# Attention stage: PSUM banks for the transposed weights, and the order of value bias, normalisation, transposes and output matmuls

A Trainium2 kernel in raw Bass, reviewed for correctness before it was run.

## The reference

~~~python
import numpy as np
import jax
import jax.numpy as jnp
def _softmax(x, axis=-1):
    return jax.nn.softmax(x, axis=axis)
def _gelu(x):
    return jax.nn.gelu(x, approximate=True)
def _silu(x):
    return jax.nn.silu(x)
def _sigmoid(x):
    return jax.nn.sigmoid(x)
def _layernorm(x, axis=-1, eps=1e-05):
    m = jnp.mean(x, axis=axis, keepdims=True)
    v = jnp.var(x, axis=axis, keepdims=True)
    return (x - m) / jnp.sqrt(v + eps)
def _scatter_add(tgt, idx, src, axis=0):
    return tgt.at[idx].add(src)
def _segment_sum(src, seg, n):
    return jax.ops.segment_sum(src, seg, n)
kernel_name = 'mk_audio_tower_d1_tok_audfeat256_r4_7dd29d'
def setup_inputs(seed: int=0):
    np.random.seed(seed)
    _w = jnp.asarray
    def _rec_inputs():
        import jax
        import jax.numpy as jnp
        _rk = jax.random.key(seed)
        x = -5.07413e-05 + 0.999912 * jax.random.normal(jax.random.fold_in(_rk, 1), (16, 256, 64), jnp.float32)
        return x
    x = _rec_inputs()
    def _L0_tok_setup():
        import jax, jax.numpy as jnp
        from jax import lax
        import numpy as np
        B, T, C, K, STRIDE = (16, 4000, 64, 5, 2)
        EPS = 0.001
        key = jax.random.key(seed)
        k0, k1, k2, k3 = jax.random.split(key, 4)
        x = jax.random.normal(k0, (B, T, C), dtype=jnp.float32)
        w = jax.random.normal(k1, (K, 1, C), dtype=jnp.float32) * 0.1
        b = jax.random.normal(k2, (C,), dtype=jnp.float32) * 0.01
        gamma = jnp.ones((C,), dtype=jnp.float32)
        beta = jnp.zeros((C,), dtype=jnp.float32)
        alpha = jnp.full((C,), 0.25, dtype=jnp.float32) + 0.01 * jax.random.normal(k3, (C,), dtype=jnp.float32)
        return {'x': x, 'w': w, 'b': b, 'gamma': gamma, 'beta': beta, 'alpha': alpha}
    _L0_tok_all = _L0_tok_setup()
    _L0_tok_in = {k: v for k, v in _L0_tok_all.items() if k in ('w', 'b', 'gamma', 'beta', 'alpha')}
    del _L0_tok_all
    def _L0_attn_setup():
        import jax, jax.numpy as jnp
        import numpy as np
        D_MODEL = 64
        N_HEAD = 8
        def _l1_scores(q, k):
            scale = 1.0 / np.sqrt(q.shape[-1]).astype(np.float32)
            q_sbhw = q.transpose(1, 0, 2, 3)
            def one_query(qs):
                return -jnp.sum(jnp.abs(qs[:, None, :, :] - k), axis=-1) * scale
            s = jax.lax.map(one_query, q_sbhw)
            return s.transpose(1, 0, 2, 3)
        key = jax.random.key(seed)
        ks = jax.random.split(key, 3)
        b, t = (4, 250)
        x = jax.random.normal(ks[0], (b, t, D_MODEL), jnp.float32)
        wqv_w = 0.005 * jax.random.normal(ks[1], (3 * N_HEAD * D_MODEL, D_MODEL), jnp.float32)
        wqv_b = jnp.zeros((3 * N_HEAD * D_MODEL,), jnp.float32)
        wk = 0.005 * jnp.ones((N_HEAD, D_MODEL), jnp.float32)
        fanin_w = 0.005 * jax.random.normal(ks[2], (D_MODEL, D_MODEL), jnp.float32)
        fanin_b = jnp.zeros((D_MODEL,), jnp.float32)
        return dict(x=x, wqv_w=wqv_w, wqv_b=wqv_b, wk=wk, fanin_w=fanin_w, fanin_b=fanin_b)
    _L0_attn_all = _L0_attn_setup()
    _L0_attn_in = {k: v for k, v in _L0_attn_all.items() if k in ('wqv_w', 'wqv_b', 'wk', 'fanin_w', 'fanin_b')}
    del _L0_attn_all
    def _L0_ffn_setup():
        import jax, jax.numpy as jnp
        import numpy as np
        E, D, H, TOP_K = (6, 64, 64, 2)
        ROUTER_H = D // 2
        key = jax.random.key(seed)
        ks = jax.random.split(key, 12)
        s = 1.0 / np.sqrt(D)
        sh = 1.0 / np.sqrt(H)
        sr = 1.0 / np.sqrt(ROUTER_H)
        return {'features': jax.random.normal(ks[0], (8, 1024, D), dtype=jnp.float32), 'router_w1': jax.random.uniform(ks[1], (D, ROUTER_H), jnp.float32, -s, s), 'router_b1': jnp.zeros((ROUTER_H,), jnp.float32), 'router_w2': jax.random.uniform(ks[2], (ROUTER_H, E), jnp.float32, -sr, sr), 'router_b2': jnp.zeros((E,), jnp.float32), 'expert_w1': jax.random.uniform(ks[3], (E, D, H), jnp.float32, -s, s), 'expert_b1': jnp.zeros((E, H), jnp.float32), 'expert_w2': jax.random.uniform(ks[4], (E, H, H), jnp.float32, -sh, sh), 'expert_b2': jnp.zeros((E, H), jnp.float32), 'expert_w3': jax.random.uniform(ks[5], (E, H, D), jnp.float32, -sh, sh), 'expert_b3': jnp.zeros((E, D), jnp.float32)}
    _L0_ffn_all = _L0_ffn_setup()
    _L0_ffn_in = {k: v for k, v in _L0_ffn_all.items() if k in ('router_w1', 'router_b1', 'router_w2', 'router_b2', 'expert_w1', 'expert_b1', 'expert_w2', 'expert_b2', 'expert_w3', 'expert_b3')}
    del _L0_ffn_all
    return {'x': x, 'L0_tok_w': _L0_tok_in['w'], 'L0_tok_b': _L0_tok_in['b'], 'L0_tok_gamma': _L0_tok_in['gamma'], 'L0_tok_beta': _L0_tok_in['beta'], 'L0_tok_alpha': _L0_tok_in['alpha'], 'L0_attn_wqv_w': _L0_attn_in['wqv_w'], 'L0_attn_wqv_b': _L0_attn_in['wqv_b'], 'L0_attn_wk': _L0_attn_in['wk'], 'L0_attn_fanin_w': _L0_attn_in['fanin_w'], 'L0_attn_fanin_b': _L0_attn_in['fanin_b'], 'L0_ffn_router_w1': _L0_ffn_in['router_w1'], 'L0_ffn_router_b1': _L0_ffn_in['router_b1'], 'L0_ffn_router_w2': _L0_ffn_in['router_w2'], 'L0_ffn_router_b2': _L0_ffn_in['router_b2'], 'L0_ffn_expert_w1': _L0_ffn_in['expert_w1'], 'L0_ffn_expert_b1': _L0_ffn_in['expert_b1'], 'L0_ffn_expert_w2': _L0_ffn_in['expert_w2'], 'L0_ffn_expert_b2': _L0_ffn_in['expert_b2'], 'L0_ffn_expert_w3': _L0_ffn_in['expert_w3'], 'L0_ffn_expert_b3': _L0_ffn_in['expert_b3']}
def reference(x, L0_tok_w, L0_tok_b, L0_tok_gamma, L0_tok_beta, L0_tok_alpha, L0_attn_wqv_w, L0_attn_wqv_b, L0_attn_wk, L0_attn_fanin_w, L0_attn_fanin_b, L0_ffn_router_w1, L0_ffn_router_b1, L0_ffn_router_w2, L0_ffn_router_b2, L0_ffn_expert_w1, L0_ffn_expert_b1, L0_ffn_expert_w2, L0_ffn_expert_b2, L0_ffn_expert_w3, L0_ffn_expert_b3):
    import jax
    import jax.numpy as jnp
    def _L0_tok_ref(x, w, b, gamma, beta, alpha):
        import jax, jax.numpy as jnp
        from jax import lax
        import numpy as np
        B, T, C, K, STRIDE = (16, 4000, 64, 5, 2)
        EPS = 0.001
        y = lax.conv_general_dilated(x, w, window_strides=(STRIDE,), padding='SAME', dimension_numbers=('NWC', 'WIO', 'NWC'), feature_group_count=C) + b
        mean = jnp.mean(y, axis=(1, 2), keepdims=True)
        var = jnp.var(y, axis=(1, 2), keepdims=True)
        yn = (y - mean) * lax.rsqrt(var + EPS) * gamma + beta
        return jnp.where(yn > 0, yn, alpha * yn)
    def _L0_attn_ref(x, wqv_w, wqv_b, wk, fanin_w, fanin_b):
        import jax, jax.numpy as jnp
        import numpy as np
        D_MODEL = 64
        N_HEAD = 8
        def _l1_scores(q, k):
            scale = 1.0 / np.sqrt(q.shape[-1]).astype(np.float32)
            q_sbhw = q.transpose(1, 0, 2, 3)
            def one_query(qs):
                return -jnp.sum(jnp.abs(qs[:, None, :, :] - k), axis=-1) * scale
            s = jax.lax.map(one_query, q_sbhw)
            return s.transpose(1, 0, 2, 3)
        b, t, d = x.shape
        h = N_HEAD
        v = (x @ wqv_w.T + wqv_b).reshape(b, t, 3 * h, d)
        q, vf, vb = (v[:, :, :h], v[:, :, h:2 * h], v[:, :, 2 * h:])
        k = x[:, :, None, :] * wk[None, None]
        a = _l1_scores(q, k)
        a = jnp.concatenate([a, jnp.zeros((b, 1, t, h), a.dtype)], axis=1)
        a = jax.nn.softmax(a, axis=1)[:, :t]
        bf = jnp.einsum('bsdh,bshw->bdhw', a, vf)
        bb = jnp.einsum('bdsh,bshw->bdhw', a, vb)
        o = (bf + bb).sum(axis=2).reshape(b, t, d)
        y = o * jax.nn.sigmoid(1.702 * o)
        y = y @ fanin_w.T + fanin_b
        return x + y
    def _L0_ffn_ref(features, router_w1, router_b1, router_w2, router_b2, expert_w1, expert_b1, expert_w2, expert_b2, expert_w3, expert_b3):
        import jax, jax.numpy as jnp
        import numpy as np
        E, D, H, TOP_K = (6, 64, 64, 2)
        ROUTER_H = D // 2
        rh = jax.nn.relu(features @ router_w1 + router_b1)
        expert_logits = jax.nn.softmax(rh @ router_w2 + router_b2, axis=-1)
        top_w, top_i = jax.lax.top_k(expert_logits, TOP_K)
        routing_weights = jax.nn.softmax(top_w, axis=-1)
        h1 = jax.nn.relu(jnp.einsum('bsd,edh->bseh', features, expert_w1) + expert_b1)
        h2 = jax.nn.relu(jnp.einsum('bseh,ehf->bsef', h1, expert_w2) + expert_b2)
        expert_out = jnp.einsum('bsef,efo->bseo', h2, expert_w3) + expert_b3
        sel = jnp.take_along_axis(expert_out, top_i[:, :, :, None], axis=2)
        combined = jnp.sum(sel * routing_weights[..., None], axis=2)
        return combined
    h = _L0_tok_ref(x, L0_tok_w, L0_tok_b, L0_tok_gamma, L0_tok_beta, L0_tok_alpha)
    h = h + _L0_attn_ref(_layernorm(h, axis=-1), L0_attn_wqv_w, L0_attn_wqv_b, L0_attn_wk, L0_attn_fanin_w, L0_attn_fanin_b)
    h = h + _L0_ffn_ref(_layernorm(h, axis=-1), L0_ffn_router_w1, L0_ffn_router_b1, L0_ffn_router_w2, L0_ffn_router_b2, L0_ffn_expert_w1, L0_ffn_expert_b1, L0_ffn_expert_w2, L0_ffn_expert_b2, L0_ffn_expert_w3, L0_ffn_expert_b3)
    return h
_drawn_inputs = setup_inputs
def setup_inputs(seed=0):
    import zlib
    import numpy as np
    out = dict(_drawn_inputs(seed))
    spreads = {'L0_tok_gamma': (1.0, 0.2),
     'L0_tok_beta': (0.0, 0.1),
     'L0_attn_wqv_b': (0.0, 0.8),
     'L0_attn_wk': (0.004999999888241291, 0.6),
     'L0_attn_fanin_b': (0.0, 0.1),
     'L0_ffn_router_b1': (0.0, 0.329),
     'L0_ffn_router_b2': (0.0, 0.1),
     'L0_ffn_expert_b1': (0.0, 0.8),
     'L0_ffn_expert_b2': (0.0, 0.472),
     'L0_ffn_expert_b3': (0.0, 0.1)}
    factors = {'L0_tok_alpha': 3.797, 'L0_attn_wqv_w': 8.0, 'L0_attn_fanin_w': 8.0}
    for name, (base, spread) in spreads.items():
        noise = np.random.default_rng([zlib.crc32(name.encode()), seed]).standard_normal(out[name].shape)
        drawn = base * np.exp(spread * noise) if base else spread * noise
        out[name] = jnp.asarray(drawn.astype(out[name].dtype))
    for name, factor in factors.items():
        out[name] = (out[name] * factor).astype(out[name].dtype)
    return out
~~~

## The kernel before

This version passed the check below.

Parts that the change does not touch are left out, as marked.

~~~python
from contextlib import ExitStack
import concourse.bass as bass
from concourse import mybir
F32 = mybir.dt.float32
BF16 = mybir.dt.bfloat16
ALU = mybir.AluOpType
ACT = mybir.ActivationFunctionType
AX = mybir.AxisListType
NB, T_IN, C = 16, 256, 64
TAPS = 5
T = T_IN // 2
NH = 8
P = 128
BG = 2
NG = NB // BG
GC = BG * T
TQ = 4
NJ = 32 // 2
HEADS_PER_BANK = 512 // GC
NE, RH = 6, 32
TINY = 1e-30
CONV_EPS, LN_EPS = 1e-3, 1e-5
X_ROWS = T_IN + 4
LOAD_G = 2
GH = NG // 2
EARLY = (slice(0, BG), slice(BG, NB))
LATE = (slice(0, NB - BG), slice(NB - BG, NB))
PARTS = 3
PART_ROWS = (0, 64, 96)
CK = PARTS * BG * NE
COLS = {}
for _names in ([("ident", P), ("conv_w", TAPS), ("wk", NH), ("bq", NH), ("wq", 4 * 2 * C),
# ... lines 33 to 41 left out
    else:
        NCOLS = _at
ROWS = {}
_at = 0
for _name, _n in [("conv_b", NB // 2 * C), ("gamma", C), ("beta", C), ("alpha", C), ("fan_b", C),
                  ("rb2", NE), ("lower", NE * NE), ("bv", 2 * NH * C)]:
    ROWS[_name] = (_at, _at + _n)
    _at += _n
NROWS = _at
def build(nc, x_t, cols, cols2, rows, out):
    with ExitStack() as ctx:
        def sb(name, shape):
            return ctx.enter_context(nc.sbuf_tensor(name, shape, F32))
        def sem(name):
            return ctx.enter_context(nc.semaphore(name))
# ... lines 57 to 60 left out
        pick_b = ctx.enter_context(nc.sbuf_tensor("pick_b", [P, NE * P], BF16))
        part_b = ctx.enter_context(nc.sbuf_tensor("part_b", [P, NB * NE], BF16))
        cwT_b = ctx.enter_context(nc.sbuf_tensor("cwT_b", [P, NG, T], BF16))
# ... lines 64 to 72 left out
        XT = sb("XT", [P, NB, T])
# ... lines 74 to 77 left out
        abs_wk = sb("abs_wk", [P, NH])
        sgn_wk = sb("sgn_wk", [P, NH])
        inv_wk = sb("inv_wk", [P, NH])
        wk8 = sb("wk8", [P, NH])
        sum_wq = sb("sum_wq", [P, P])
        sum_bq = sb("sum_bq", [P, P])
        sum_b = sb("sum_b", [P, 1])
        sum_q = sb("sum_q", [P, 4])
        half_sgn = sb("half_sgn", [P, 4, C])
        rest = sb("rest", [P, GC])
        opening = ctx.enter_context(nc.sbuf_tensor("opening", [P, GC], BF16))
        head_row = ctx.enter_context(nc.sbuf_tensor("head_row", [P, NH, P], BF16))
        hot = sb("hot", [P, NH, 62])
        window = sb("window", [P, 2, NH, 32])
        qn = sb("qn", [P, NH, BG, T])
        D = sb("D", [P, 2, TQ, NH * GC])
        V = sb("V", [P, BG, 2, NH * C])
        A = sb("A", [P, NH, BG, T])
        AT = sb("AT", [P, NH, BG, T])
        den = sb("den", [P, NH, BG])
        den1 = sb("den1", [P, NH, BG])
        rden = sb("rden", [P, NH, BG])
        OT = sb("OT", [P, NG, T])
        ps = ctx.enter_context(nc.psum_tensor("ps", [P, 8, 512], F32))
        R = ps[:, 0:4, :].rearrange("p k (h n) -> p (k h) n", n=GC)
        def cst(name):
            k, a, b = COLS[name]
            return const[k][:, a:b]
        QV_AT = COLS["wq"][1]
        BV_AT = ROWS["bv"][0]
        XT_BANK, XT_BANKS = (6, 4), 4
        FAN_BANK, X2T_BANK, RH_BANK, CWT_BANK = (4, 7), (6, 7), (4, 7), (4, 7)
        def conv_psum(n):
            return ps[:, 4, 0:BG * C] if n == 0 else ps[:, 0:2, :].rearrange("p k n -> p (k n)")[:, 0:(NB - BG) * C]
        def late_psum(n, banks):
            k = banks[n]
            return ps[:, k, 0:BG * C] if n else ps[:, k:k + 2, :].rearrange("p k n -> p (k n)")[:, 0:(NB - BG) * C]
        def rw(name):
            a, b = ROWS[name]
            return row[:, a:b]
        def size(b):
            return b.stop - b.start
        def groups(b):
            return range(b.start // BG, b.stop // BG)
        def gsl(b):
            return slice(b.start // BG, b.stop // BG)
        def unit(n):
            return slice(n * GH, (n + 1) * GH)
        def halves(b):
            m = b.start + (size(b) + 1) // 2
            return slice(b.start, m), slice(m, b.stop)
        def flat(ap):
            return ap.rearrange("p a b -> p (a b)")
        ident = cst("ident")
        wq = cst("wq").rearrange("p (m n) -> p m n", m=4)
        wv = cst("wv")
        xc_flat = flat(xc[:])
        X2T = xc_flat[:, 0:NG * T].rearrange("p (g t) -> p g t", g=NG)
        rhT = xc_flat[:, NG * T:2 * NG * T].rearrange("p (g t) -> p g t", g=NG)
        xn_flat = xn2x[:].rearrange("p b i c -> p (b i c)")
        cwT = xn_flat[:, 0:NG * T].rearrange("p (g t) -> p g t", g=NG)
# ... lines 139 to 171 left out
        opening_ready = sem("opening_ready")
        vp_ready, v_ready = sem("vp_ready"), sem("v_ready")
        win_ready = sem("win_ready")
        dve_half, act_half = sem("dve_half"), sem("act_half")
        half_free = sem("half_free")
        e_ready = sem("e_ready")
        norm_step = sem("norm_step")
        a_ready = sem("a_ready")
        tp_ready, at_ready = sem("tp_ready"), sem("at_ready")
        o_done, o_saved = sem("o_done"), sem("o_saved")
        gate_ready, y_ready, fan_done = pair("gate_ready"), pair("y_ready"), pair("fan_done")
# ... lines 183 to 192 left out
        NHALF = NJ
        STEPS = NJ // 2
        BANKS = 4
        ACT_PIECES = ((0, 1), (2, 1), (3, 1))
        PIECES = [(g, b) for g in range(TQ) for b in range(BG)]
        UNITS = [(n, e) for n in range(2) for e in range(NE)]
# ... lines 199 to 212 left out
        def _(pool):
# ... lines 214 to 218 left out
            def root(n, turn):
                b = (EARLY, EARLY, LATE)[turn - 1][n]
                pool.wait_ge(var_ready[n], turn)
                nc.gpsimd.tensor_tensor(small[:, 5, b], small[:, 1, b], minus_half[:, b],
                                        ALU.pow).then_inc(root_ready[n], 1)
            def residual(part):
                if part == 0:
                    for n in range(2):
# ... lines 227 to 229 left out
                else:
                    nc.gpsimd.tensor_tensor(base[:], base[:], rw("fan_b").unsqueeze(1).to_broadcast([P, NB, C]),
                                            ALU.add).then_inc(base_ready, 1)
            def split_opening(G):
                pool.wait_ge(win_ready, G * NHALF + 2)
# ... lines 235 to 257 left out
            def copy_x(G, last):
                pool.wait_ge(vp_ready, G * BG + BG)
                pool.wait_ge(qsum_psum, G + 1)
                copy = nc.gpsimd.tensor_copy(flat(x_now[:]), flat(XT[:])[:, bass.ds(G * GC, GC)])
# ... lines 262 to 295 left out
        def relu_piece(engine, G, J, half, g, b):
# ... lines 297 to 299 left out
            if engine is nc.scalar:
                return nc.scalar.activation(dst, qn[:, :, b, :], ACT.Relu, bias=minus_x)
            return nc.vector.tensor_scalar(dst, qn[:, :, b, :], minus_x, 0.0, ALU.add, ALU.max)
        @block.scalar
        def _(act):
# ... lines 305 to 341 left out
            def save_cwt(n):
                g = gsl(LATE[n])
                act.wait_ge(cwt_psum[n], 1)
                src = late_psum(n, CWT_BANK)[0:CK, :]
                nc.scalar.activation(flat(cwT_b[0:CK, g, :]), src, ACT.Copy).then_inc(cwt_ready[n], 1)
                nc.scalar.activation(flat(cwT[0:CK, g, :]), src, ACT.Copy).then_inc(cwt_ready[n], 1)
            def pieces(G, J, halves=(0, 1)):
                for half in halves:
                    act.wait_ge(half_free, G * NHALF + J * 2 + (half + 1))
                    for g, b in ACT_PIECES:
                        piece = relu_piece(nc.scalar, G, J, half, g, b)
                    piece.then_inc(act_half, 1)
            def first_opening(G, bank):
                act.wait_ge(qsum_psum, G + 1)
                nc.scalar.activation(opening[:], ps[:, bank, 0:GC], ACT.Identity, bias=sum_b[:]).then_inc(first_part, 1)
            def attention(G, last=False):
                act.wait_ge(half_free, G * NHALF + (NHALF + 2))
                for k in range(BANKS):
                    for hd in range(HEADS_PER_BANK * k, HEADS_PER_BANK * (k + 1)):
                        for b in range(BG):
                            e = nc.scalar.activation(
                                A[:, hd, b, :], R[:, hd, b * T:(b + 1) * T], ACT.Exp, scale=-0.25,
                                bias=flat(neg_xw[:])[:, bass.ds(G * (BG * NH) + (b * NH + hd), 1)],
                                accum_out=den[:, hd, b:b + 1])
                    e.then_inc(e_ready, 1)
                if not last:
                    first_opening(G + 1, 0)
                for k in range(BANKS):
                    act.wait_ge(tp_ready, G * BANKS + (k + 1))
                    nc.scalar.activation(AT[:, 2 * k:2 * k + 2, :, :],
                                         ps[:, 4 + k % 2, :].rearrange("p (h b t) -> p h b t", h=2, b=BG),
                                         ACT.Copy).then_inc(at_ready, 1)
            act.wait_ge(const_loaded, 16)
            act.wait_ge(rows_ready, 1)
            for at in PART_ROWS:
                nc.scalar.activation(head_row[at:at + 32, :, :],
                                     ident[at:at + 32, at:at + NH].unsqueeze(2).to_broadcast([32, NH, P]),
                                     ACT.Copy).then_inc(rows_ready, 1)
            square(0, 1)
            positive(0)
            square(0, 2)
            act.wait_ge(conv_done[1], 1)
            nc.scalar.activation(flat(h[:, EARLY[1], :]), conv_psum(1), ACT.Copy).then_inc(conv_saved, 1)
            save_xt(0, (0,))
            square(1, 1)
            act.wait_ge(sum_b_ready, 1)
            first_opening(0, 3)
            nc.scalar.activation(small[:, 7, 0:1], ones[:, 0:1], ACT.Exp)
            act.wait_ge(neg_x_ready[0], 2)
            act.wait_ge(q_ready, 2)
            for k in range(NHALF):
                pieces(0, k // 2, (k % 2,))
                if k == 3:
                    positive(1)
                if k == 7:
                    square(1, 2)
                if k == 13:
                    save_xt(1, (0, 1))
                if k == 14:
                    save_xt(1, (2, 3))
            act.wait_ge(xw_ready[0], 1)
# ... lines 403 to 455 left out
        def _(dve):
# ... lines 457 to 471 left out
            def conv_sum(n):
                dve.wait_ge(conv_done[0] if n == 0 else conv_saved, 1)
                sum_c(conv_source(n), EARLY[n]).then_inc(sum_in[n], 1)
            def conv_centre(n):
# ... lines 476 to 482 left out
            def conv_variance(n):
                b = EARLY[n]
                dve.wait_ge(sum_out[n], 2)
                nc.vector.tensor_scalar(small[:, 1, b], ps[:, 2, NB + b.start:NB + b.stop], 1.0 / (T * C), CONV_EPS,
                                        ALU.mult, ALU.add).then_inc(var_ready[n], 1)
            def affine(n, part):
                b = EARLY[n]
                if part == 0:
                    dve.wait_ge(root_ready[n], 1)
                    step(nc.vector.tensor_tensor(h[:, b, :], over_b(rw("gamma"), b), over_c(5, b), ALU.mult))
                if part == 1:
                    step(nc.vector.tensor_tensor(tmp[:, b, :], tmp[:, b, :], h[:, b, :], ALU.mult))
                if part == 2:
                    nc.vector.tensor_tensor(tmp[:, b, :], tmp[:, b, :], over_b(rw("beta"), b),
                                            ALU.add).then_inc(yn_ready[n], 1)
                    dve.wait_ge(yn_ready[n], 1)
            def prelu(n, part):
                b = EARLY[n]
                if part == 0:
                    step(nc.vector.scalar_tensor_tensor(out=h[:, b, :], in0=tmp[:, b, :], scalar=0.0,
                                                        in1=over_b(rw("alpha"), b), op0=ALU.min, op1=ALU.mult))
                else:
                    dve.wait_ge(pos_ready[n], 1)
                    step(nc.vector.tensor_tensor(h[:, b, :], h[:, b, :], tmp2[:, b, :], ALU.add))
            def norm_mean(b):
                step(sum_c(h[:, b, :], b))
                step(nc.vector.tensor_scalar(small[:, 4, b], small[:, 0, b], 1.0 / C, None, ALU.mult))
            def norm_centre(n, b):
                nc.vector.tensor_tensor(tmp[:, b, :], h[:, b, :], over_c(4, b), ALU.subtract).then_inc(centred[n], 1)
            def norm_variance(n, turn):
# ... lines 513 to 515 left out
                nc.vector.tensor_scalar(small[:, 1, b], small[:, 0, b], 1.0 / C, LN_EPS,
                                        ALU.mult, ALU.add).then_inc(var_ready[n], 1)
            def norm_scale(n, i):
                b = EARLY[n]
                dve.wait_ge(root_ready[n], 2)
                nc.vector.tensor_tensor(xn2x[:, b, i, :], tmp[:, b, :], over_c(5, b), ALU.mult).then_inc(xn_ready[n], 1)
            def negate_x(n):
                for b in (EARLY[0],) if n == 0 else halves(EARLY[1]):
                    dve.wait_ge(xt_ready[n], (1, XT_BANKS)[n] if b.stop in (BG, NB) else 2)
                    for parity in range(2):
                        rows = slice(C * parity, C * parity + C)
                        src = XT[rows, b, :].rearrange("p b (g j i) -> p i b j g", g=TQ, i=2)[:, parity, :, :, :]
                        nc.vector.tensor_scalar(neg_x[rows, b, :, :], src, -1.0, None,
                                                ALU.mult).then_inc(neg_x_ready[n], 1)
            def save_xw(n):
                b = EARLY[n]
                dve.wait_ge(xw_psum[n], 1)
                nc.vector.tensor_copy(flat(neg_xw[:, b, :]), ps[:, 4, 0:size(b) * NH]).then_inc(xw_ready[n], 1)
            def save_q(G):
                for turn in range(2):
                    dve.wait_ge(qp_ready, G * 2 + (turn + 1))
                    for bank in range(2):
                        for k in range(2):
                            hd = 4 * bank + 2 * turn + k
                            ins = nc.vector.tensor_scalar(
                                qn[:, hd, :, :],
                                ps[:, 4 + 2 * turn + bank, k * GC:(k + 1) * GC].rearrange("p (b t) -> p b t", b=BG),
                                cst("bq")[:, hd:hd + 1], inv_wk[:, hd:hd + 1], ALU.add, ALU.mult)
                    ins.then_inc(q_ready, 1)
            def pieces(G, J, halves=(0, 1)):
                for half in halves:
                    dve.wait_ge(half_free, G * NHALF + J * 2 + (half + 1))
                    for g, b in PIECES:
                        if (g, b) not in ACT_PIECES:
                            piece = relu_piece(nc.vector, G, J, half, g, b)
                    piece.then_inc(dve_half, 1)
            def subtract_first(G, bank):
                dve.wait_ge(first_part, G + 1)
                for to in (rest, opening):
                    ins = nc.vector.scalar_tensor_tensor(out=to[64:P, :], in0=ps[64:P, bank, 0:GC],
                                                         scalar=sum_b[64:P, :], in1=opening[64:P, :], op0=ALU.add,
                                                         op1=ALU.subtract)
                ins.then_inc(rest_ready, 1)
            def attention(G, last):
                if not last:
                    dve.wait_ge(act_half, G * NHALF + NHALF)
                    save_q(G + 1)
                for b in range(BG):
                    dve.wait_ge(vp_ready, G * BG + (BG + b + 1))
                    nc.vector.tensor_tensor(V[:, b, :, :], ps[:, 4 + 2 * b:6 + 2 * b, :],
                                            rw("bv").rearrange("p (d n) -> p d n", d=2), ALU.add).then_inc(v_ready, 1)
                    if b == 0:
                        dve.wait_ge(e_ready, G * BANKS + BANKS)
                        nc.vector.tensor_scalar(den1[:], den[:], 1.0, None, ALU.add).then_inc(norm_step, 1)
                        dve.wait_ge(norm_step, G * 2 + 1)
                        nc.vector.reciprocal(rden[:], den1[:]).then_inc(norm_step, 1)
                        dve.wait_ge(norm_step, G * 2 + 2)
                    for k in range(2 * b, 2 * b + 2):
                        hs = slice(HEADS_PER_BANK * k, HEADS_PER_BANK * (k + 1))
                        nc.vector.tensor_tensor(A[:, hs, :, :], A[:, hs, :, :],
                                                rden[:, hs, :].unsqueeze(3).to_broadcast([P, HEADS_PER_BANK, BG, T]),
                                                ALU.mult).then_inc(a_ready, 1)
                if not last:
                    subtract_first(G + 1, 0)
                    dve.wait_ge(q_ready, G * 2 + 4)
                    pieces(G + 1, 0)
            def save_o(G):
                dve.wait_ge(o_done, G + 1)
                nc.vector.tensor_copy(flat(OT[:])[:, bass.ds(G * T, T)], ps[:, 6, 0:T]).then_inc(o_saved, 1)
            def gated(n):
                b = LATE[n]
                dve.wait_ge(gate_ready[n], 1)
                nc.vector.scalar_tensor_tensor(out=flat(tmp[:, b, :]), in0=flat(tmp2[:, b, :]), scalar=1.0,
                                               in1=flat(OT[:, gsl(b), :]), op0=ALU.add,
                                               op1=ALU.mult).then_inc(y_ready[n], 1)
            def add_residual(n):
                b = LATE[n]
                dve.wait_ge(base_ready, 1)
                dve.wait_ge(fan_done[n], 1)
                step(nc.vector.scalar_tensor_tensor(out=flat(h[:, b, :]), in0=late_psum(n, FAN_BANK), scalar=0.5,
                                                    in1=flat(base[:, b, :]), op0=ALU.mult, op1=ALU.add))
            def second_scale(n):
                b = LATE[n]
                dve.wait_ge(root_ready[n], 3)
                nc.vector.tensor_tensor(tmp[:, b, :], tmp[:, b, :], over_c(5, b), ALU.mult).then_inc(x2_ready[n], 1)
            def router_in(n):
                b = LATE[n]
                dve.wait_ge(logit_psum[n], 1)
                nc.vector.tensor_tensor(rt[:, 4, b], ps[:, 7, 0:size(b) * NE].rearrange("p (b e) -> p b e", e=NE),
                                        rw("rb2").unsqueeze(1).to_broadcast([P, size(b), NE]),
                                        ALU.add).then_inc(logit_read, 1)
                dve.wait_ge(logit_read, n + 1)
                step(nc.vector.tensor_reduce(small[:, 6, b], rt[:, 4, b], AX.X, ALU.max))
                nc.vector.tensor_tensor(rt[:, 0, b], rt[:, 4, b], over_e(6, b), ALU.subtract).then_inc(exp_in[n], 1)
            def router_out(n):
# ... lines 611 to 614 left out
                dve.wait_ge(exp_out[n], 1)
                step(nc.vector.tensor_reduce(small[:, 6, b], r[:, 1], AX.X, ALU.add))
                step(nc.vector.reciprocal(small[:, 7, b], small[:, 6, b]))
                nc.vector.tensor_tensor(r[:, 2], r[:, 1], over_e(7, b), ALU.mult).then_inc(exp_in[n], 1)
                dve.wait_ge(exp_in[n], 2)
                shape = [P, size(b), NE, NE]
                mine = r[:, 2].unsqueeze(3).to_broadcast(shape)
                other = r[:, 2].unsqueeze(2).to_broadcast(shape)
                lower = rw("lower").rearrange("p (e f) -> p e f", e=NE).unsqueeze(1).to_broadcast(shape)
                step(nc.vector.tensor_tensor(rank_a, other, mine, ALU.is_equal))
                step(nc.vector.tensor_tensor(rank_a, rank_a, lower, ALU.mult))
                step(nc.vector.tensor_tensor(rank_b, other, mine, ALU.is_gt))
                step(nc.vector.tensor_tensor(rank_a, rank_a, rank_b, ALU.add))
                step(nc.vector.tensor_reduce(r[:, 5], rank_a, AX.X, ALU.add))
                step(nc.vector.tensor_scalar(r[:, 6], r[:, 5], 1.5, None, ALU.is_lt))
                dve.wait_ge(exp_out[n], 2)
                step(nc.vector.tensor_tensor(r[:, 6], r[:, 6], r[:, 3], ALU.mult))
                step(nc.vector.tensor_reduce(small[:, 6, b], r[:, 6], AX.X, ALU.add))
                step(nc.vector.reciprocal(small[:, 7, b], small[:, 6, b]))
                step(nc.vector.tensor_tensor(r[:, 7], r[:, 6], over_e(7, b), ALU.mult))
                both = r[:, 7].rearrange("p (g i) e -> p g (i e)", i=BG)
                part = part_b[:].rearrange("p (g n) -> p g n", g=NG)[:, g, :]
                step(nc.vector.tensor_copy(part, both))
                step(nc.vector.tensor_copy(cw[:, g, 0, :], part))
                step(nc.vector.tensor_tensor(both, both, cw[:, g, 0, :], ALU.subtract))
                step(nc.vector.tensor_copy(part, both))
                step(nc.vector.tensor_copy(cw[:, g, 1, :], part))
                nc.vector.tensor_tensor(cw[:, g, 2, :], both, cw[:, g, 1, :], ALU.subtract).then_inc(cw_ready[n], 1)
            def weigh(u):
# ... lines 644 to 648 left out
            def finish(n):
                dve.wait_ge(y_psum, NE * (n + 1))
                b = slice(n * BG * GH, (n + 1) * BG * GH)
                nc.vector.tensor_tensor(flat(result[:, b, :]), flat(h[:, b, :]), ps[:, 6 + n, :],
                                        ALU.add).then_inc(result_ready, 1)
            dve.wait_ge(const_loaded, 16)
            for k in range(TAPS):
# ... lines 656 to 663 left out
            step(nc.vector.tensor_tensor(inv_wk[:], inv_wk[:], sgn_wk[:], ALU.mult))
            nc.vector.tensor_scalar(wk8[:], abs_wk[:], -0.125, None, ALU.mult).then_inc(wk_ready, 1)
            step(nc.vector.memset(sum_wq[:], 0.0))
            step(nc.vector.memset(sum_bq[:], 0.0))
# ... lines 668 to 771 left out
        def _(pe):
            pe.sem_inc(half_free, 2)
            pe.sem_inc(vp_ready, BG)
            pe.sem_inc(o_saved, 1)
            def convolve(g):
                if g % LOAD_G == 0:
                    pe.wait_ge(x_loaded[g // LOAD_G], 16)
                out_ap = conv_psum(0) if g == 0 else conv_psum(1)[:, (g - 1) * P:g * P]
                for k in range(TAPS):
                    ins = nc.tensor.matmul(out_ap, xc[:, g, k:k + T_IN:2],
                                           conv[:, k, :], start=False, stop=(k == TAPS - 1), skip_group_check=True)
                if g in (0, NG - 1):
                    ins.then_inc(conv_done[min(g, 1)], 1)
            def sum_tokens(n, turn):
                pe.wait_ge(sum_in[n], turn + 1)
                b = EARLY[n]
                nc.tensor.matmul(ps[:, 2, NB * turn + b.start:NB * turn + b.stop], ones[:], small[:, 0, b],
                                 start=True, stop=True, skip_group_check=True).then_inc(sum_out[n], 1)
            def transpose_x(n):
                pe.wait_ge(xn_ready[n], 2)
                for m in range(size(EARLY[n])):
                    ins = nc.tensor.transpose(ps[:, XT_BANK[n] + m // 4, (m % 4) * T:(m % 4 + 1) * T],
                                              xn2x[:, EARLY[n].start + m, :, :].rearrange("p i c -> p (i c)"), ident)
                ins.then_inc(xt_psum[n], 1)
            def weigh_x(n):
                pe.wait_ge(xt_ready[n], (1, XT_BANKS)[n])
                for b in range(size(EARLY[n])):
                    ins = nc.tensor.matmul(ps[:, 4, b * NH:(b + 1) * NH], XT[0:C, EARLY[n].start + b, :], wk8[0:C, :],
                                           start=(b == 0), stop=True, skip_group_check=True)
                ins.then_inc(xw_psum[n], 1)
            def project_q(x, turns=(0, 1)):
                for turn in turns:
                    for k in range(2):
                        for half in range(2):
                            rows = slice(C * half, C * half + C)
                            ins = nc.tensor.matmul(ps[:, 4 + 2 * turn + half, k * GC:(k + 1) * GC],
                                                   wq[rows, 2 * turn + k, :], x[rows, :, :],
                                                   start=(k == 0), stop=True, skip_group_check=True)
                    ins.then_inc(qp_ready, 1)
            def sum_opening(x, bank):
                nc.tensor.matmul(ps[:, bank, 0:GC], sum_wq[:], x, start=True, stop=True,
                                 skip_group_check=True).then_inc(qsum_psum, 1)
            def start_distances(G):
                pe.wait_ge(opening_ready, G + 1)
                for hd in range(NH):
                    nc.tensor.matmul(R[:, hd, :], head_row[:, hd, :], opening[:],
                                     start=(hd % HEADS_PER_BANK == 0), stop=False, skip_group_check=True)
            def distances(G, J, halves=(0, 1)):
                for half in halves:
                    pe.wait_ge(win_ready, G * NHALF + J * 2 + (half + 1))
                    pe.wait_ge(dve_half, G * NHALF + J * 2 + (half + 1))
                    pe.wait_ge(act_half, G * NHALF + J * 2 + (half + 1))
                    for hd in range(NH):
                        for g in range(TQ):
                            ins = nc.tensor.matmul(R[32 * g:32 * g + 32, hd, :], window[:, half, hd, :],
                                                   D[:, half, g, hd * GC:(hd + 1) * GC],
                                                   start=False, stop=False, skip_group_check=True,
                                                   tile_position=(0, 32 * g))
                    ins.then_inc(half_free, 1)
            def attention(G, last):
                pe.wait_ge(x_copied, G + 1)
                pe.wait_ge(o_saved, G + 1)
                if not last:
                    project_q(x_next)
                    pe.wait_ge(e_ready, G * BANKS + 1)
                    sum_opening(x_next[:], 0)
                for b in range(BG):
                    if last:
                        pe.wait_ge(q_ready, G * 2 + 2)
                    else:
                        pe.wait_ge(q_ready, G * 2 + (3 + b))
                    for half in range(2):
                        rows = slice(C * half, C * half + C)
                        ins = nc.tensor.matmul(ps[:, 4 + 2 * b + half, :], x_now[rows, b, :], wv[rows, :],
                                               start=True, stop=True)
                    ins.then_inc(vp_ready, 1)
                for k in range(BANKS):
                    if k < BG:
                        pe.wait_ge(v_ready, G * BG + 1)
                    pe.wait_ge(a_ready, G * BANKS + (k + 1))
                    if k >= 2:
                        pe.wait_ge(at_ready, G * BANKS + (k - 1))
                    for n in range(HEADS_PER_BANK * BG):
                        ins = nc.tensor.transpose(ps[:, 4 + k % 2, n * T:(n + 1) * T],
                                                  A[:, 2 * k + n // 2, n % 2, :], ident)
                    ins.then_inc(tp_ready, 1)
                pe.wait_ge(v_ready, G * BG + BG)
                for k in range(BANKS):
                    pe.wait_ge(at_ready, G * BANKS + (k + 1))
                    for hd in range(HEADS_PER_BANK * k, HEADS_PER_BANK * (k + 1)):
                        for d in range(2):
                            for b in range(BG):
                                ins = nc.tensor.matmul(ps[C * b:C * b + C, 6, 0:T],
                                                       V[:, b, d, hd * C:(hd + 1) * C], (AT, A)[d][:, hd, b, :],
                                                       start=(hd == 0 and d == 0), stop=(hd == NH - 1 and d == 1),
                                                       skip_group_check=True)
                ins.then_inc(o_done, 1)
                if not last:
                    pe.wait_ge(e_ready, G * BANKS + BANKS)
                    start_distances(G + 1)
            def project_y(n):
                pe.wait_ge(const2_loaded, 16)
                pe.wait_ge(y_ready[n], 1)
                for g in groups(LATE[n]):
                    at = g - gsl(LATE[n]).start
                    ins = nc.tensor.matmul(late_psum(n, FAN_BANK)[:, at * P:(at + 1) * P],
                                           flat(tmp[:])[:, g * T:(g + 1) * T], cst("fan"),
                                           start=(at % GH == 0), stop=True, skip_group_check=True)
                ins.then_inc(fan_done[n], 1)
            def transpose_x2(n):
                pe.wait_ge(x2_ready[n], 1)
                for g in groups(LATE[n]):
                    at = g - gsl(LATE[n]).start
                    ins = nc.tensor.transpose(late_psum(n, X2T_BANK)[:, at * P:(at + 1) * P],
                                              flat(tmp[:])[:, g * T:(g + 1) * T], ident)
                ins.then_inc(x2t_psum[n], 1)
            def router_first(n):
                pe.wait_ge(x2t_ready[n], 1)
                for g in groups(LATE[n])[::GH]:
                    at, end = g - gsl(LATE[n]).start, min(g + GH, gsl(LATE[n]).stop)
                    ins = nc.tensor.matmul(late_psum(n, RH_BANK)[0:BG * RH, at * T:(at + end - g) * T], cst("rw1"),
                                           X2T[:, g:end, :], start=True, stop=True)
                ins.then_inc(rh_psum[n], 1)
            def router_second(n):
                pe.wait_ge(rh_ready[n], 1)
                for g in groups(LATE[n]):
                    at = g - gsl(LATE[n]).start
                    ins = nc.tensor.matmul(ps[:, 7, at * BG * NE:(at + 1) * BG * NE], rhT[0:BG * RH, g, :],
                                           cst("rw2")[0:BG * RH, :], start=(at == 0), stop=True, skip_group_check=True)
                ins.then_inc(logit_psum[n], 1)
            def transpose_cw(n):
                pe.wait_ge(cw_ready[n], 1)
                for g in groups(LATE[n]):
                    at = g - gsl(LATE[n]).start
                    ins = nc.tensor.transpose(late_psum(n, CWT_BANK)[0:CK, at * T:(at + 1) * T], flat(cw[:, g, :, :]),
                                              ident)
                ins.then_inc(cwt_psum[n], 1)
            def first_layer(u):
# ... lines 910 to 912 left out
                if e == 0:
                    pe.wait_ge(x2t_ready[n], 1)
                nc.tensor.matmul(ps[:, u % 2, :], cst("w1")[:, e * P:(e + 1) * P], X2T[:, unit(n), :],
                                 start=True, stop=True).then_inc(h1_psum, 1)
            def second_layer(u):
# ... lines 918 to 920 left out
                if e == 0:
                    pe.wait_ge(cwt_ready[n], 2)
                nc.tensor.matmul(ps[:, 4 + u % 2, :], pick_b[0:CK, e * P:(e + 1) * P], cwT_b[0:CK, unit(n), :],
                                 start=True, stop=True)
                pe.wait_ge(h1_ready, u + 1)
                nc.tensor.matmul(ps[:, 2 + u % 2, :], cst("w2")[:, e * P:(e + 1) * P], H1[:, u % 2, :],
                                 start=True, stop=True).then_inc(h2_psum, 1)
            def third_layer(u):
                n, e = UNITS[u]
                if e == 0:
                    for g in range(GH):
                        nc.tensor.matmul(ps[:, 6 + n, g * P:(g + 1) * P], cwT[0:CK, n * GH + g, :],
                                         cst("b3")[0:CK, :], start=(g == 0), stop=False, skip_group_check=True)
                pe.wait_ge(h2c_ready, u + 1)
                for g in range(GH):
                    ins = nc.tensor.matmul(ps[:, 6 + n, g * P:(g + 1) * P], H2c[:, u % 2, g * T:(g + 1) * T],
                                           cst("w3")[:, e * P:(e + 1) * P], start=False, stop=(e == NE - 1),
                                           skip_group_check=True)
# ... lines 939 to 941 left out
            for bank, n in ((4, BG * C), (0, 512), (1, (NB - BG) * C - 512)):
                nc.tensor.matmul(ps[:, bank, 0:n], ones[0:1, :], rw("conv_b")[0:1, 0:n], start=True, stop=False,
                                 skip_group_check=True)
            pe.wait_ge(conv_ready, 1)
# ... lines 946 to 1062 left out
def kernel(**inputs):
# ... lines 1064 to 1067 left out
    args = [nc.dram_tensor(name, a.shape, mybir.dt.from_np(a.dtype), kind="ExternalInput").ap()
            for name, a in arrays.items()]
    out = nc.dram_tensor("out", (NB, T, C), F32, kind="ExternalOutput").ap()
# ... lines 1071 to 1073 left out
~~~

## The change

The transposes of the normalised attention weights move from two alternating banks (4 and 5) to one bank per head pair, banks 1 to 4, because the score banks are free once the exponentials have been read. VectorE then normalises the first two head pairs before it adds the value bias, so TensorE can begin transposing sooner. TensorE interleaves the remaining transposes with the output matmuls, so ScalarE's copies to `AT` overlap matrix work.

~~~diff
--- before.py
+++ after.py
@@ -104,8 +104,9 @@
             k, a, b = COLS[name]
             return const[k][:, a:b]
         QV_AT = COLS["wq"][1]
         BV_AT = ROWS["bv"][0]
+        AT_BANK = 1
         XT_BANK, XT_BANKS = (6, 4), 4
         FAN_BANK, X2T_BANK, RH_BANK, CWT_BANK = (4, 7), (6, 7), (4, 7), (4, 7)
         def conv_psum(n):
             return ps[:, 4, 0:BG * C] if n == 0 else ps[:, 0:2, :].rearrange("p k n -> p (k n)")[:, 0:(NB - BG) * C]
@@ -368,9 +369,9 @@
                     first_opening(G + 1, 0)
                 for k in range(BANKS):
                     act.wait_ge(tp_ready, G * BANKS + (k + 1))
                     nc.scalar.activation(AT[:, 2 * k:2 * k + 2, :, :],
-                                         ps[:, 4 + k % 2, :].rearrange("p (h b t) -> p h b t", h=2, b=BG),
+                                         ps[:, AT_BANK + k, :].rearrange("p (h b t) -> p h b t", h=2, b=BG),
                                          ACT.Copy).then_inc(at_ready, 1)
             act.wait_ge(const_loaded, 16)
             act.wait_ge(rows_ready, 1)
             for at in PART_ROWS:
@@ -559,19 +560,20 @@
             def attention(G, last):
                 if not last:
                     dve.wait_ge(act_half, G * NHALF + NHALF)
                     save_q(G + 1)
-                for b in range(BG):
-                    dve.wait_ge(vp_ready, G * BG + (BG + b + 1))
-                    nc.vector.tensor_tensor(V[:, b, :, :], ps[:, 4 + 2 * b:6 + 2 * b, :],
-                                            rw("bv").rearrange("p (d n) -> p d n", d=2), ALU.add).then_inc(v_ready, 1)
-                    if b == 0:
-                        dve.wait_ge(e_ready, G * BANKS + BANKS)
-                        nc.vector.tensor_scalar(den1[:], den[:], 1.0, None, ALU.add).then_inc(norm_step, 1)
-                        dve.wait_ge(norm_step, G * 2 + 1)
-                        nc.vector.reciprocal(rden[:], den1[:]).then_inc(norm_step, 1)
-                        dve.wait_ge(norm_step, G * 2 + 2)
-                    for k in range(2 * b, 2 * b + 2):
+                dve.wait_ge(e_ready, G * BANKS + BANKS)
+                nc.vector.tensor_scalar(den1[:], den[:], 1.0, None, ALU.add).then_inc(norm_step, 1)
+                dve.wait_ge(norm_step, G * 2 + 1)
+                nc.vector.reciprocal(rden[:], den1[:]).then_inc(norm_step, 1)
+                dve.wait_ge(norm_step, G * 2 + 2)
+                for part in range(2):
+                    for b in range(BG) if part else ():
+                        dve.wait_ge(vp_ready, G * BG + (BG + b + 1))
+                        nc.vector.tensor_tensor(V[:, b, :, :], ps[:, 4 + 2 * b:6 + 2 * b, :],
+                                                rw("bv").rearrange("p (d n) -> p d n", d=2),
+                                                ALU.add).then_inc(v_ready, 1)
+                    for k in range(2 * part, 2 * part + 2):
                         hs = slice(HEADS_PER_BANK * k, HEADS_PER_BANK * (k + 1))
                         nc.vector.tensor_tensor(A[:, hs, :, :], A[:, hs, :, :],
                                                 rden[:, hs, :].unsqueeze(3).to_broadcast([P, HEADS_PER_BANK, BG, T]),
                                                 ALU.mult).then_inc(a_ready, 1)
@@ -844,28 +846,30 @@
                         rows = slice(C * half, C * half + C)
                         ins = nc.tensor.matmul(ps[:, 4 + 2 * b + half, :], x_now[rows, b, :], wv[rows, :],
                                                start=True, stop=True)
                     ins.then_inc(vp_ready, 1)
-                for k in range(BANKS):
-                    if k < BG:
+                def transpose_a(k):
+                    pe.wait_ge(a_ready, G * BANKS + (k + 1))
+                    if k == BANKS - 1:
                         pe.wait_ge(v_ready, G * BG + 1)
-                    pe.wait_ge(a_ready, G * BANKS + (k + 1))
-                    if k >= 2:
-                        pe.wait_ge(at_ready, G * BANKS + (k - 1))
                     for n in range(HEADS_PER_BANK * BG):
-                        ins = nc.tensor.transpose(ps[:, 4 + k % 2, n * T:(n + 1) * T],
+                        ins = nc.tensor.transpose(ps[:, AT_BANK + k, n * T:(n + 1) * T],
                                                   A[:, 2 * k + n // 2, n % 2, :], ident)
                     ins.then_inc(tp_ready, 1)
-                pe.wait_ge(v_ready, G * BG + BG)
+                transpose_a(0)
+                transpose_a(1)
                 for k in range(BANKS):
+                    pe.wait_ge(v_ready, G * BG + BG)
                     pe.wait_ge(at_ready, G * BANKS + (k + 1))
                     for hd in range(HEADS_PER_BANK * k, HEADS_PER_BANK * (k + 1)):
                         for d in range(2):
                             for b in range(BG):
                                 ins = nc.tensor.matmul(ps[C * b:C * b + C, 6, 0:T],
                                                        V[:, b, d, hd * C:(hd + 1) * C], (AT, A)[d][:, hd, b, :],
                                                        start=(hd == 0 and d == 0), stop=(hd == NH - 1 and d == 1),
                                                        skip_group_check=True)
+                    if k + 2 < BANKS:
+                        transpose_a(k + 2)
                 ins.then_inc(o_done, 1)
                 if not last:
                     pe.wait_ge(e_ready, G * BANKS + BANKS)
                     start_distances(G + 1)
~~~

## The check

The check is the build for the chip, then a run in the instruction-level simulator with its race detector on. The run must end, and the outputs must be finite and agree with the reference within bounds. The ways it can end:

A. it passes
B. a data race: two accesses to the same memory (SBUF, PSUM or DRAM) that nothing orders, a PSUM bank conflict among them
C. a semaphore race: a wait that different increments can meet, or an increment or clear that is not ordered with a wait and can change what the wait sees
D. deadlock or hang: instructions wait on each other for ever, whether the build finds the cycle, the simulator stops, or the run times out
E. NaN or inf turns up in an output or on the way
F. wrong values: finite, but they differ from the reference by more than the check allows
G. a read of memory that was never written or still holds another tile's data, or an access out of bounds
H. the build refuses the kernel: no space, an operand or instruction that the hardware rules do not allow, or a check of the builder such as low-precision accumulation
I. the chip stops the program with an error

## The review, before the run

**Banks 1 to 3, scores against transposes.** ScalarE's `Exp` reads R in banks 0 to 3. `transpose_a(0)` now writes bank 1 with no `e_ready` wait of its own. It waits `a_ready >= G*4+1`, and VectorE posts that only after `dve.wait_ge(e_ready, G * BANKS + BANKS)`. All four exponential banks are therefore read before any transpose, by a chain through VectorE. This holds for `last` too, because the VectorE wait is unconditional.

**Banks 1 to 3, transposes against the next group's scores.** `start_distances(G + 1)` writes banks 0 to 3. Before it, TensorE has waited `at_ready` up to `G*4+4`, so ScalarE has finished copying out of banks 1 to 4. The old `k >= 2` wait on `at_ready` is gone, and correctly so: each k has its own bank within a trip.

**Bank 0.** `sum_opening(x_next[:], 0)` writes it, and `first_opening` and `subtract_first` read it. The transposes use `AT_BANK + k` = 1, 2, 3, 4 and never touch it.

**Bank 4.** It holds half of the b=0 values, which VectorE reads. k=3 is the only transpose there. It waits `v_ready >= G*2+1`, and the loop has already waited `G*2+2`. Later uses of bank 4 (`project_q`, the fan-in and `second_layer` among them) come after the `at_ready` wait for k=3.

**Bank 6.** The b=1 values sit in banks 6 and 7. `pe.wait_ge(v_ready, G * BG + BG)` precedes the first output matmul. `o_saved` still guards the next trip.

**Accumulation flags.** The output group in bank 6 stays open while `transpose_a(2)` and `transpose_a(3)` write banks 3 and 4. The Trainium skill's page "PSUM — Partial Sum Buffer" says a starting matmul clears written-bits only in its own bank and quadrants, so bank 6 keeps its sums. The transposes leave bits set in banks 1 to 3, and `start=(hd % HEADS_PER_BANK == 0)` clears each bank before the next scores.

R's groups are never closed with `stop=True`, and the transposes carry no `skip_group_check`. The earlier version already ran `first_layer` unskipped with `start=True` into banks 0 and 1 over the same groups, whose matmuls carry `skip_group_check=True` and never a stop, and it passed.

**Deadlock.** VectorE order is `save_q`, `e_ready`, mults 0 and 1, both V adds, mults 2 and 3. TensorE order is `project_q`, `sum_opening`, value matmuls, transposes 0 and 1, wait for V, outputs 0, transpose 2, outputs 1, transpose 3, outputs 2 and 3. From VectorE's attention of the same trip the value matmuls need only `q_ready` from `save_q`. The exponentials need only `half_free`. `first_opening` sits before the `AT` copies on ScalarE and needs `qsum_psum`, which TensorE posts before any transpose. No cycle exists.

**Counts per trip.** `a_ready`, `tp_ready` and `at_ready` each rise by 4, and `v_ready`, `vp_ready` and `norm_step` each rise by 2, as before. Each has one producing engine. `o_done` hangs on the last output matmul: `transpose_a` has its own local `ins`, and no transpose follows k=3.

**SBUF reuse.** `AT` head pairs are disjoint across k. In the next group ScalarE overwrites `AT` only after a `tp_ready` that follows the previous outputs in TensorE order. `V` is rewritten after `vp_ready`, which also follows them. `den` and `rden` keep their `norm_step` waits, and the k=2 and k=3 mults read the same `rden`.

**Layout and numerics.** Source, identity, column placement and the `(h b t)` view are unchanged. The output sum keeps its order over heads and directions. `for b in range(BG) if part else ()` parses as intended.

**Least trust.** The main TensorE sequence is not shown. If `first_layer(0)` and `first_layer(1)` ran before the last attention call, bank 1 would be overwritten. The visible lines of `first_layer` wait only for `x2t_ready`, not for the exponentials. That fits a place after attention, where the `a_ready` and `at_ready` waits cover banks 0 to 3. The other first-seven-group work uses banks 4 to 7 and meets the same value writes as before.

Chances: A 0.89, B 0.04, C 0.01, D 0.02, E 0.005, F 0.02, G 0.005, H 0.01, I 0.00.

Forecast: A

## The result

The version passed the check.

## Which parts matter

Each of these was run through the same check:

- the change without its part at lines 563 to 573 (from `for b in range(BG):`) of the kernel before: passed the check

## Why

The run passed, so what needs explaining is why banks 1 to 4 are free whenever a transpose writes them. Every order below is read from the code. The runs show only that the three versions run pass the check.

**Banks 1 to 3 against the exponentials.** `HEADS_PER_BANK` is 512 // 256 = 2, so heads 2 to 7 of `R` lie in banks 1 to 3, and ScalarE's `Exp` reads them. Before the transposes TensorE's one direct wait on `e_ready` is for G*4+1, ahead of `sum_opening` and only when not `last`; it does not cover banks 1 to 3. `transpose_a(k)` waits `a_ready` at `G * BANKS + (k + 1)`. VectorE posts the first of these only after `dve.wait_ge(e_ready, G * BANKS + BANKS)`, so all four banks are read by then.

A small slip would break this: normalising pairs 0 and 1 as soon as `e_ready` reaches G*4+2. `transpose_a(1)` could then write bank 2 while ScalarE still reads heads 4 and 5 there, a bank conflict (not run).

**Bank 0.** `sum_opening(x_next[:], 0)` leaves the next opening there. VectorE reads it in `subtract_first`, which stands after all four multiplications. With `AT_BANK = 0`, `transpose_a(0)` would wait only for the first multiplication and could overwrite bank 0 before that read (not run). The offset of 1 avoids this.

**Bank 4.** Of the transposes, only those of k = 3 write it, and VectorE's b = 0 bias add must have read it first. `transpose_a(3)` is called in the loop at k = 1, after `pe.wait_ge(v_ready, G * BG + BG)`. Its own wait for `G * BG + 1` is therefore already met. The b = 0 add also stands before multiplication 3 on VectorE.

**Banks 1 to 4 against the next writers.** TensorE waits `at_ready` at G*4+4 before its last output matmuls. That wait stands before `start_distances(G + 1)` and before the next trip's `project_q`. The old `k >= 2` guard protected the sharing of two banks; with one bank per k, each bank takes one pair's transposes a trip.

**Bank 6.** The output sum stays open while pairs 2 and 3 are transposed into banks 3 and 4. A clear reaches only its own bank, so the sum survives. In banks 1 to 3, `start=(hd % HEADS_PER_BANK == 0)` begins each later score bank afresh. The pass also shows that the check accepts unskipped transposes over these score groups, whose matmuls carry `skip_group_check=True` and never a stop.

**Progress.** TensorE issues the value matmuls before any wait on `a_ready` or `v_ready`, so VectorE's waits on `vp_ready` do not depend on a transpose of the same trip. ScalarE copies k = 0 to 3 in order, and TensorE posts `tp_ready` in that order. TensorE waits for the copy of pair 0 before transposing pair 2, but the copy itself waits for `tp_ready` at G*4+1, and `first_opening`, which stands before the copies, waits for `qsum_psum`, which TensorE posts before any transpose.

**The run with a part left out.** With VectorE's old loop restored and the rest kept, the check also passes. In that order the `e_ready` wait still precedes the first multiplication, and the b = 0 add precedes it too. The new VectorE order is therefore not needed for correctness; the chain through `e_ready` and `a_ready` exists in both.

The evidence does not settle whether the bank move or the TensorE interleaving would pass without the other; neither was run alone. Nothing shown measures any gain in speed.

## On a chip

The skill's PSUM page says that two engines on one bank and quadrant at once raise an error on the chip, and the waits in the code keep the transposes apart from the reads of banks 1 to 4. Nothing shown is a run on a chip, so real overlap, the written-bits left by the transposes, and timing there stay open.

## The review in hindsight

The forecast was right. The deciding step was following `a_ready` back through VectorE to `dve.wait_ge(e_ready, G * BANKS + BANKS)`, because before the transposes TensorE shows no wait of its own for the exponentials of banks 1 to 3. The review also replaced the removed `k >= 2` guard with a reason: each pair now has its own bank.

Its doubt about unskipped transposes over score groups never closed with a stop was answered with a precedent in the code, `first_layer` with `start=True` into banks 0 and 1.

One flaw is real but small. The sentence "The other first-seven-group work uses banks 4 to 7 and meets the same value writes as before" names banks but no buffer and no line, so a reader cannot check it. The claim that mattered for the later users of banks 0 to 3, the `a_ready` and `at_ready` waits in TensorE order, stands without it.

## What to carry to other kernels

When a PSUM buffer moves to other banks, list the last reader and the next writer of each new bank, and follow the semaphores between them even when they pass through a third engine. Before dropping a guard that existed because banks alternated, check that a trip no longer reuses a bank for it and that each bank's next writer, in this trip or the next, still waits for the copy out. A matmul that starts a new sum clears written-bits over its whole bank in the quadrants it writes, so check that no starting matmul or transpose interleaved into an open sum writes the same bank in the same quadrants.
